# A change to a kernel

A Trainium2 kernel in Tile. Each change is traced through the code before it is run; then its result is given, and at the end why.

## The inputs

The reference program's inputs, by name, type and shape:

~~~text
x: float32 [16, 128, 1024]
ctx_4096: float32 [16, 128, 1024]
L0_xattn_Wq: float32 [1024, 1024]
L0_xattn_bq: float32 [1024]
L0_xattn_Wk: float32 [1024, 256]
L0_xattn_bk: float32 [256]
L0_xattn_Wv: float32 [1024, 256]
L0_xattn_bv: float32 [256]
L0_xattn_Wo: float32 [1024, 1024]
L0_xattn_bo: float32 [1024]
L0_ffn_kernel: bool [1024, 1024]
L0_ffn_scale: float32 []
~~~

## The kernel

This version passes the check below.

~~~python
import math
from contextlib import ExitStack
import concourse.bass as bass
import concourse.tile as tile
from concourse import mybir
from concourse.masks import make_identity
from concourse._compat import with_exitstack
FP = mybir.dt.float32
FR = mybir.dt.float32r
U8 = mybir.dt.uint8
AF = mybir.ActivationFunctionType
ALU = mybir.AluOpType
AX = mybir.AxisListType
PSUM = bass.MemoryType.PSUM
P = 128
EPS = 1e-5
FRACTION_EXC = 0.8
class Stream:
    def __init__(self):
        self.queue, self.events, self.now, self.n = [], [], 0.0, 0
    def add(self, *gens):
        self.queue.extend(gens)
    def later(self, us, fn):
        self.n += 1
        self.events.append((self.now + us, self.n, fn))
    def due(self):
        while self.events and min(self.events)[0] <= self.now:
            event = min(self.events)
            self.events.remove(event)
            self.now += event[2]() or 0.0
    def drain(self):
        while self.queue:
            self.due()
            try:
                self.now += next(self.queue[0])
            except StopIteration:
                self.queue.pop(0)
        while self.events:
            event = min(self.events)
            self.events.remove(event)
            self.now += event[2]() or 0.0
def mixed(dense, light):
    for us in dense:
        yield us
        yield next(light, 0.0)
    yield from light
@with_exitstack
def kernel_body(
    ctx: ExitStack,
    tc: tile.TileContext,
    x: bass.AP,
    key_value: bass.AP,
    Wq: bass.AP,
    bq: bass.AP,
    Wk: bass.AP,
    bk: bass.AP,
    Wv: bass.AP,
    bv: bass.AP,
    Wo: bass.AP,
    bo: bass.AP,
    ffn_w: bass.AP,
    ffn_scale: bass.AP,
    out: bass.AP,
):
    nc = tc.nc
    B, S, D = x.shape
    KV = Wk.shape[1]
    F = ffn_w.shape[1]
    HD = 32
    NG = D // KV
    NI = P // HD
    NA = KV // P
    NC = D // P
    GB = 2
    T = GB * S
    HALF = 512
    assert S == P and F == D and NG == NI and NC == NA * NG
    n_exc = round(D * FRACTION_EXC)
    w_inh = -FRACTION_EXC / (1.0 - FRACTION_EXC)
    scale = 1.0 / math.sqrt(HD)
    const = ctx.enter_context(tc.tile_pool(name="const", bufs=1))
    work = ctx.enter_context(tc.tile_pool(name="work", bufs=1))
    small = ctx.enter_context(tc.tile_pool(name="small", bufs=4))
    ps_mm = ctx.enter_context(tc.tile_pool(name="ps_mm", bufs=2, space=PSUM))
    ps_tp = ctx.enter_context(tc.tile_pool(name="ps_tp", bufs=2, space=PSUM))
    ps_sc = ctx.enter_context(tc.tile_pool(name="ps_sc", bufs=4, space=PSUM))
    ident = const.tile([P, P], FP, name="ident")
    make_identity(nc, ident)
    minus_half = const.tile([P, 1], FP, name="minus_half")
    nc.gpsimd.memset(minus_half, -0.5)
    wk_sb = const.tile([P, NC, KV], FP, name="wk_sb")
    wv_sb = const.tile([P, NC, KV], FP, name="wv_sb")
    wq_sb = const.tile([P, NA, NC, HALF], FP, name="wq_sb")
    wo_sb = const.tile([P, NA, NG, D], FP, name="wo_sb")
    wf_sb = const.tile([P, NC, F], FR, name="wf_sb")
    bqT = const.tile([P, NA, NG], FP, name="bqT")
    bkT = const.tile([P, NA], FP, name="bkT")
    bv_b = const.tile([P, KV], FP, name="bv_b")
    bo_b = const.tile([P, D], FP, name="bo_b")
    fscale = const.tile([P, 1], FP, name="fscale")
    xs, xns, cs = {}, {}, {}
    def load_ctx(b):
        c_t = work.tile([P, D], FP, tag="ctx", name=f"ctx{b}", bufs=2)
        nc.sync.dma_start(out=c_t, in_=key_value[b])
        cs[b] = c_t
    def load_x(b):
        x_t = work.tile([P, D], FP, tag="xn", name=f"xn{b}", bufs=2)
        nc.sync.dma_start(out=x_t, in_=x[b])
        xns[b] = x_t
    def load_residual(b):
        x_t = work.tile([P, D], FP, tag="x", name=f"x{b}", bufs=3)
        nc.sync.dma_start(out=x_t, in_=x[b])
        nc.gpsimd.tensor_add(x_t, x_t, bo_b)
        xs[b] = x_t
    load_ctx(0)
    nc.sync.dma_start(out=wk_sb, in_=Wk.rearrange("(c p) n -> p c n", p=P))
    load_ctx(1)
    nc.sync.dma_start(out=wv_sb, in_=Wv.rearrange("(c p) n -> p c n", p=P))
    load_x(0)
    load_x(1)
    nc.gpsimd.dma_start(out=bkT, in_=bk)
    nc.gpsimd.dma_start(out=bv_b, in_=bv.partition_broadcast(P))
    nc.gpsimd.dma_start(out=bqT, in_=bq.rearrange("p (a g) -> p a g", a=NA))
    nc.gpsimd.dma_start(out=bo_b, in_=bo.partition_broadcast(P))
    nc.gpsimd.dma_start(out=fscale, in_=ffn_scale.partition_broadcast(P))
    bqs = const.tile([P, NA, NG], FP, name="bqs")
    for a in range(NA):
        nc.sync.dma_start(
            out=wq_sb[:, a],
            in_=Wq.rearrange("(c p) n -> p c n", p=P)[:, :, a * HALF : (a + 1) * HALF],
        )
    for a in range(NA):
        nc.sync.dma_start(
            out=wo_sb[:, a], in_=Wo.rearrange("(a g p) n -> p a g n", g=NG, p=P)[:, a]
        )
    raws = []
    def load_ffn():
        fw = ffn_w.rearrange("(c p) n -> p c n", p=P)
        for h in range(2):
            raw = work.tile([P, NC // 2, F], U8, tag="x", name=f"raw{h}", bufs=3)
            nc.sync.dma_start(out=raw, in_=fw[:, h * NC // 2 : (h + 1) * NC // 2])
            raws.append(raw)
    def convert_ffn():
        row_w = const.tile([P, 1], FP, name="row_w")
        nc.gpsimd.memset(row_w, 1.0)
        nc.gpsimd.affine_select(
            out=row_w,
            in_=row_w,
            compare_op=ALU.is_ge,
            fill=w_inh,
            base=n_exc % P - 1,
            pattern=[[0, 1]],
            channel_multiplier=-1,
        )
        for c in range(NC):
            raw = raws[c // (NC // 2)][:, c % (NC // 2)]
            if (c + 1) * P <= n_exc:
                nc.gpsimd.tensor_copy(wf_sb[:, c], raw)
            elif c * P >= n_exc:
                nc.vector.tensor_scalar_mul(wf_sb[:, c], raw, w_inh)
            else:
                nc.vector.tensor_scalar_mul(wf_sb[:, c], raw, row_w)
    def half_stats(stats, src, k):
        nc.vector.bn_stats(stats[:, k], src[:, k * HALF : (k + 1) * HALF])
    def normalize(dst, src, stats, name):
        mv = small.tile([P, 2], FP, tag="mv", name=f"mv_{name}")
        nc.vector.bn_aggr(mv, stats)
        ve = small.tile([P, 1], FP, tag="ve", name=f"ve_{name}")
        nc.vector.tensor_scalar_add(ve, mv[:, 1:2], EPS)
        rstd = small.tile([P, 1], FP, tag="rstd", name=f"rs_{name}")
        nc.gpsimd.tensor_tensor(rstd, ve, minus_half, ALU.pow)
        nc.vector.tensor_scalar(dst, src, mv[:, 0:1], rstd, ALU.subtract, ALU.mult)
    def new_stats(name):
        return small.tile([P, D // HALF, 6], FP, tag="stats", name=f"st_{name}")
    def transpose_to(dst, src, cols, name):
        for h in range(NC // 4):
            tp = ps_tp.tile([P, 4, P], FP, tag="tp", name=f"tp_{name}_{h}")
            for j in range(4):
                c = 4 * h + j
                nc.tensor.transpose(tp[:, j], src[:, c * P : (c + 1) * P], ident)
            if h % 2 == 0:
                nc.scalar.copy(dst[:, 4 * h : 4 * h + 4, cols], tp)
            else:
                nc.vector.tensor_copy(dst[:, 4 * h : 4 * h + 4, cols], tp)
            yield 0.45
    def accumulate(mm, pairs):
        n = len(pairs)
        for k, (lhsT, rhs) in enumerate(pairs):
            nc.tensor.matmul(mm, lhsT=lhsT, rhs=rhs, start=k == 0, stop=k == n - 1)
            if k % 2 == 1 and k < n - 1:
                yield 2 * rhs.shape[-1] / 600
    cTs, xTs, kTs, vs, qTs = {}, {}, {}, {}, {}
    def prep_ctx(grp):
        cT = work.tile([P, NC, T], FP, tag="cT", name=f"cT{grp}", bufs=1)
        cTs[grp] = cT
        for j in range(GB):
            src = cs.pop(grp * GB + j)
            yield from transpose_to(cT, src, slice(j * S, (j + 1) * S), f"c{grp}_{j}")
    def norm_x(b):
        stats = new_stats(f"a{b}")
        for k in range(D // HALF):
            half_stats(stats, xns[b], k)
        normalize(xns[b], xns[b], stats, f"a{b}")
    def prep_x(grp):
        xTs[grp] = work.tile([P, NC, T], FP, tag="xT", name=f"xT{grp}", bufs=1)
        for j in range(GB):
            b = grp * GB + j
            yield from transpose_to(xTs[grp], xns.pop(b), slice(j * S, (j + 1) * S), f"x{b}")
    def prep_k(grp):
        kT = work.tile([P, NA, T], FP, tag="kT", name=f"kT{grp}", bufs=2)
        kTs[grp] = kT
        for a in range(NA):
            mm = ps_mm.tile([P, T], FP, tag="mm", name=f"k_{grp}_{a}")
            yield from accumulate(
                mm, [(wk_sb[:, c, a * P : (a + 1) * P], cTs[grp][:, c]) for c in range(NC)]
            )
            nc.scalar.activation(kT[:, a], mm, AF.Identity, bias=bkT[:, a : a + 1])
            yield 0.85
    def prep_v(grp):
        for j in range(GB):
            b = grp * GB + j
            v = work.tile([P, KV], FP, tag="v", name=f"v{b}", bufs=4)
            mm = ps_mm.tile([P, KV], FP, tag="mm", name=f"v_{b}")
            yield from accumulate(
                mm, [(cTs[grp][:, c, j * S : (j + 1) * S], wv_sb[:, c]) for c in range(NC)]
            )
            nc.vector.tensor_add(v, mm, bv_b)
            vs[b] = v
            yield 0.85
    def prep_q(grp, a):
        qT = work.tile([P, NG, T], FP, tag="qT", name=f"qT{grp}_{a}", bufs=2)
        qTs[grp, a] = qT
        for g in range(NG):
            mm = ps_mm.tile([P, T], FP, tag="mm", name=f"q_{grp}_{a}_{g}")
            yield from accumulate(
                mm, [(wq_sb[:, a, c, g * P : (g + 1) * P], xTs[grp][:, c]) for c in range(NC)]
            )
            if g % 2 == 0:
                nc.scalar.activation(
                    qT[:, g], mm, AF.Identity, bias=bqs[:, a, g : g + 1], scale=scale
                )
            else:
                nc.vector.tensor_scalar(
                    qT[:, g], mm, scale, bqs[:, a, g : g + 1], ALU.mult, ALU.add
                )
            yield 0.85
    yTs = {}
    def scores(b, a):
        grp, cols = b // GB, slice(b % GB * S, (b % GB + 1) * S)
        qT, kT = qTs[grp, a], kTs[grp]
        tiles = [ps_sc.tile([P, NG, S], FP, tag="sc", name=f"sc_{b}_{a}_{i}") for i in range(NI)]
        for g in range(NG):
            for i in range(NI):
                rows = slice(i * HD, (i + 1) * HD)
                nc.tensor.matmul(
                    tiles[i][:, g],
                    lhsT=qT[rows, g, cols],
                    rhs=kT[rows, a, cols],
                    start=True,
                    stop=True,
                )
        return tiles
    def exponentials(b, a, i, tile_):
        n = f"{b}_{a}_{i}"
        negm = small.tile([P, NG], FP, tag="negm", name=f"negm_{n}")
        nc.vector.tensor_reduce(negm, tile_, AX.X, ALU.max, negate=True)
        p = work.tile([P, NG, S], FP, tag="p", name=f"p_{n}", bufs=4)
        total = small.tile([P, NG], FP, tag="total", name=f"total_{n}")
        for g in range(NG):
            nc.scalar.activation(
                p[:, g],
                tile_[:, g],
                AF.Exp,
                bias=negm[:, g : g + 1],
                accum_out=total[:, g : g + 1],
            )
        return p, total
    def divide(b, a, i, p, total):
        inv = small.tile([P, NG], FP, tag="inv", name=f"inv_{b}_{a}_{i}")
        nc.vector.reciprocal(inv, total)
        nc.vector.tensor_mul(p, p, inv.unsqueeze(2).to_broadcast([P, NG, S]))
    def turn(b, a, i, p):
        tp = ps_tp.tile([P, NG, S], FP, tag="tp", name=f"tpp_{b}_{a}_{i}")
        for g in range(NG):
            nc.tensor.transpose(tp[:, g], p[:, g], ident)
        pt = work.tile([P, NG, S], FP, tag="pt", name=f"pt_{b}_{a}_{i}", bufs=4)
        if i % 2 == 0:
            nc.scalar.copy(pt, tp)
        else:
            nc.vector.tensor_copy(pt, tp)
        return pt
    def weighted(b, a, pts):
        mm = ps_mm.tile([P, NG, S], FP, tag="mm", name=f"av_{b}_{a}")
        for i in range(NI):
            h = a * NI + i
            nc.tensor.matmul(
                mm[i * HD : (i + 1) * HD],
                lhsT=vs[b][:, h * HD : (h + 1) * HD],
                rhs=pts[i],
                start=True,
                stop=True,
            )
        if a == 0:
            yTs[b] = work.tile([P, NA, NG, S], FP, tag="yT", name=f"yT{b}", bufs=1)
        nc.vector.tensor_copy(yTs[b][:, a], mm)
    x2Ts, x2ns = {}, {}
    def out_proj(b):
        yT, x_t = yTs.pop(b), xs[b]
        stats = new_stats(f"f{b}")
        for h in range(D // HALF):
            cut = slice(h * HALF, (h + 1) * HALF)
            mm = ps_mm.tile([P, HALF], FP, tag="mm", name=f"o_{b}_{h}")
            yield from accumulate(
                mm, [(yT[:, c // NG, c % NG], wo_sb[:, c // NG, c % NG, cut]) for c in range(NC)]
            )
            nc.vector.tensor_add(x_t[:, cut], mm, x_t[:, cut])
            half_stats(stats, x_t, h)
            yield 1.7
        x2n = work.tile([P, D], FP, tag="xn", name=f"x2n{b}", bufs=2)
        normalize(x2n, x_t, stats, f"f{b}")
        x2ns[b] = x2n
    def ffn_transpose(b):
        hi = work.tile([P, NC, S], FR, tag="x2h", name=f"x2h{b}", bufs=1)
        lo = work.tile([P, NC, S], FR, tag="x2l", name=f"x2l{b}", bufs=1)
        src = x2ns.pop(b)
        x2Ts[b] = (lo, hi)
        for h in range(NC // 4):
            tp = ps_tp.tile([P, 4, P], FP, tag="tp", name=f"tp_f{b}_{h}")
            for j in range(4):
                c = 4 * h + j
                nc.tensor.transpose(tp[:, j], src[:, c * P : (c + 1) * P], ident)
            cut = slice(4 * h, 4 * h + 4)
            nc.scalar.copy(hi[:, cut], tp)
            nc.vector.tensor_tensor(lo[:, cut], tp, hi[:, cut], ALU.subtract)
            yield 0.45
    def ffn(b):
        parts, x_t = x2Ts.pop(b), xs.pop(b)
        for h in range(F // HALF):
            cut = slice(h * HALF, (h + 1) * HALF)
            mm = ps_mm.tile([P, HALF], FP, tag="mm", name=f"f_{b}_{h}")
            pairs = [(part[:, c], wf_sb[:, c, cut]) for c in range(NC) for part in parts]
            for us in accumulate(mm, pairs):
                yield us / 4
            nc.vector.scalar_tensor_tensor(
                x_t[:, cut], mm, fscale, x_t[:, cut], ALU.mult, ALU.add
            )
            yield 0.43
        nc.gpsimd.dma_start(out=out[b], in_=x_t)
    with tc.manual_schedule():
        stream = Stream()
        stream.add(prep_ctx(0), prep_k(0))
        stream.drain()
        nc.vector.tensor_scalar_mul(bqs, bqT, scale)
        for j in range(GB):
            norm_x(j)
        stream.add(prep_v(0), prep_x(0), prep_q(0, 0))
        stream.drain()
        def attend(b, a):
            tiles = scores(b, a)
            stream.now += 1.2
            pts = [None] * NI
            for i in range(NI):
                at = 0.7 + 2.4 * i
                def first(i=i):
                    p, total = exponentials(b, a, i, tiles[i])
                    stream.later(2.3, lambda: divide(b, a, i, p, total))
                    def third():
                        pts[i] = turn(b, a, i, p)
                        return 0.45
                    stream.later(4.0, third)
                stream.later(at, first)
            return pts
        NGRP = B // GB
        order = [(b, a) for b in range(B) for a in range(NA)]
        for s, (b, a) in enumerate(order):
            pts = attend(b, a)
            grp, q = b // GB, b % GB * NA + a
            nxt = grp + 1
            more = nxt < NGRP
            if q == 0:
                light = iter(())
                if more:
                    load_ctx(nxt * GB)
                    load_ctx(nxt * GB + 1)
                    light = prep_ctx(nxt)
                if b == 0:
                    load_ffn()
                    stream.later(12.0, convert_ffn)
                load_residual(b)
                if b > 0:
                    stream.add(mixed(out_proj(b - 1), light), prep_q(grp, 1), ffn_transpose(b - 1))
                else:
                    stream.add(light, prep_q(grp, 1))
            elif q == 1:
                if b > 0:
                    stream.add(ffn(b - 1))
                if more:
                    stream.add(prep_k(nxt))
                    load_x(nxt * GB)
                    load_x(nxt * GB + 1)
                    stream.later(9.0, lambda b=nxt * GB: norm_x(b))
            elif q == 2:
                load_residual(b)
                if more:
                    norm_x(nxt * GB + 1)
                    stream.add(mixed(out_proj(b - 1), prep_x(nxt)), prep_v(nxt))
                else:
                    stream.add(out_proj(b - 1))
                stream.add(ffn_transpose(b - 1))
            else:
                stream.add(ffn(b - 1))
                if more:
                    stream.add(prep_q(nxt, 0))
            stream.drain()
            weighted(b, a, pts)
            stream.now += 1.0
        stream.add(out_proj(B - 1), ffn_transpose(B - 1), ffn(B - 1))
        stream.drain()
_INS = [
    "x",
    "ctx_4096",
    "L0_xattn_Wq",
    "L0_xattn_bq",
    "L0_xattn_Wk",
    "L0_xattn_bk",
    "L0_xattn_Wv",
    "L0_xattn_bv",
    "L0_xattn_Wo",
    "L0_xattn_bo",
    "L0_ffn_kernel",
    "L0_ffn_scale",
]
_OUTS = [((16, 128, 1024), "float32")]
def kernel(**inputs):
    import numpy as _np
    import concourse.bacc as _bacc
    import concourse.tile as _tile
    from concourse import mybir as _mybir
    from concourse.bass_utils import run_bass_kernel_spmd as _run
    nc = _bacc.Bacc("TRN2", target_bir_lowering=False, num_devices=1)
    arrays, args = {}, []
    for name in _INS:
        a = _np.ascontiguousarray(inputs[name])
        if name == "L0_xattn_Wq":
            a = _np.ascontiguousarray(a.reshape(1024, 2, 4, 4, 32).transpose(0, 1, 3, 2, 4)).reshape(1024, 1024)
        elif name == "L0_xattn_bq":
            a = _np.ascontiguousarray(a.reshape(2, 4, 4, 32).transpose(1, 3, 0, 2)).reshape(128, 8)
        elif name == "L0_xattn_bk":
            a = _np.ascontiguousarray(a.reshape(2, 128).transpose(1, 0))
        elif name == "L0_xattn_Wo":
            a = _np.ascontiguousarray(a.reshape(2, 4, 4, 32, 1024).transpose(0, 2, 1, 3, 4)).reshape(1024, 1024)
        arrays[f"in_{name}_dram"] = a
        args.append(nc.dram_tensor(f"in_{name}_dram", a.shape, _mybir.dt.from_np(a.dtype), kind="ExternalInput").ap())
    for i, (shape, dtype) in enumerate(_OUTS):
        dt = _mybir.dt.from_np(_np.dtype(dtype))
        args.append(nc.dram_tensor(f"out_{i}_dram", shape, dt, kind="ExternalOutput").ap())
    with _tile.TileContext(nc) as tc:
        kernel_body(tc, *args)
    r = _run(nc, [arrays], core_ids=[0])
    got = tuple(r.results[0][f"out_{i}_dram"] for i in range(len(_OUTS)))
    return got[0]
~~~

## The check

Each version is built for the chip and then run in the instruction-level simulator with its race detector on. The run must end, and the outputs must be finite and agree with the reference within bounds. A version can fail by a data race, a semaphore race, a deadlock, NaN or inf, wrong values, a read of memory that it has not written, or a refusal by the build. The simulator fills memory that was never written with NaN and refuses most reads of bytes that still belong to an earlier tile. Tile gives a tile its slot at its first write; tiles of one tag take their slots in the order in which the code first writes them, while other ready work may be reordered; a deadlock over slots is found when the kernel is built. The race detector takes semaphore waits and drains, with what follows from them, as order. Queue order serves between TensorE's matmuls and transposes, except in the row-tile case below; on another engine it does not order a compute instruction's write after an earlier compute instruction's read, whatever the distance. It also counts as data races, when nothing orders them, two engines on one PSUM bank and 32-partition quadrant, reads included; two matmuls from different row tiles of one tiling mode into one bank and quadrant; and two Pool instructions in which different Q7 cores both read or both write the same 16 partitions, the cores being counted from each operand's start partition. A wait on an engine's compute instruction covers its earlier compute instructions. Most reads of SBUF or PSUM bytes last written under another tensor's name are refused, padding included.

## Change 1, to the kernel above

~~~diff
--- before.py
+++ after.py
@@ -110,8 +110,13 @@
     def load_residual(b):
         x_t = work.tile([P, D], FP, tag="x", name=f"x{b}", bufs=3)
         nc.sync.dma_start(out=x_t, in_=x[b])
-        nc.gpsimd.tensor_add(x_t, x_t, bo_b)
         xs[b] = x_t
+        for k in range(4):
+            cut = slice(k * D // 4, (k + 1) * D // 4)
+            stream.later(
+                6.0 + 4.0 * k,
+                lambda cut=cut: nc.gpsimd.tensor_add(x_t[:, cut], x_t[:, cut], bo_b[:, cut]) and None,
+            )
     load_ctx(0)
     nc.sync.dma_start(out=wk_sb, in_=Wk.rearrange("(c p) n -> p c n", p=P))
     load_ctx(1)
@@ -172,17 +177,6 @@
         nc.vector.tensor_scalar(dst, src, mv[:, 0:1], rstd, ALU.subtract, ALU.mult)
     def new_stats(name):
         return small.tile([P, D // HALF, 6], FP, tag="stats", name=f"st_{name}")
-    def transpose_to(dst, src, cols, name):
-        for h in range(NC // 4):
-            tp = ps_tp.tile([P, 4, P], FP, tag="tp", name=f"tp_{name}_{h}")
-            for j in range(4):
-                c = 4 * h + j
-                nc.tensor.transpose(tp[:, j], src[:, c * P : (c + 1) * P], ident)
-            if h % 2 == 0:
-                nc.scalar.copy(dst[:, 4 * h : 4 * h + 4, cols], tp)
-            else:
-                nc.vector.tensor_copy(dst[:, 4 * h : 4 * h + 4, cols], tp)
-            yield 0.45
     def accumulate(mm, pairs):
         n = len(pairs)
         for k, (lhsT, rhs) in enumerate(pairs):
@@ -190,29 +184,42 @@
             if k % 2 == 1 and k < n - 1:
                 yield 2 * rhs.shape[-1] / 600
     cTs, xTs, kTs, vs, qTs = {}, {}, {}, {}, {}
+    HC = NC // 2
+    def turned(store, srcs, grp, h, name):
+        tT = work.tile([P, HC, T], FP, tag="tT", name=f"{name}T{grp}_{h}", bufs=3)
+        store[grp, h] = tT
+        for j in range(GB):
+            b = grp * GB + j
+            src = srcs.pop(b) if h == 1 else srcs[b]
+            tp = ps_tp.tile([P, HC, P], FP, tag="tp", name=f"tp_{name}{b}_{h}")
+            for c in range(HC):
+                at = (h * HC + c) * P
+                nc.tensor.transpose(tp[:, c], src[:, at : at + P], ident)
+            dst = tT[:, :, j * S : (j + 1) * S]
+            if j == 0:
+                nc.scalar.copy(dst, tp)
+            else:
+                nc.vector.tensor_copy(dst, tp)
+            yield 0.45
     def prep_ctx(grp):
-        cT = work.tile([P, NC, T], FP, tag="cT", name=f"cT{grp}", bufs=1)
-        cTs[grp] = cT
-        for j in range(GB):
-            src = cs.pop(grp * GB + j)
-            yield from transpose_to(cT, src, slice(j * S, (j + 1) * S), f"c{grp}_{j}")
+        for h in range(2):
+            yield from turned(cTs, cs, grp, h, "c")
+    def prep_x(grp, h):
+        yield from turned(xTs, xns, grp, h, "x")
+    def chunk(store, grp, c):
+        return store[grp, c // HC][:, c % HC]
     def norm_x(b):
         stats = new_stats(f"a{b}")
         for k in range(D // HALF):
             half_stats(stats, xns[b], k)
         normalize(xns[b], xns[b], stats, f"a{b}")
-    def prep_x(grp):
-        xTs[grp] = work.tile([P, NC, T], FP, tag="xT", name=f"xT{grp}", bufs=1)
-        for j in range(GB):
-            b = grp * GB + j
-            yield from transpose_to(xTs[grp], xns.pop(b), slice(j * S, (j + 1) * S), f"x{b}")
     def prep_k(grp):
         kT = work.tile([P, NA, T], FP, tag="kT", name=f"kT{grp}", bufs=2)
         kTs[grp] = kT
         for a in range(NA):
             mm = ps_mm.tile([P, T], FP, tag="mm", name=f"k_{grp}_{a}")
             yield from accumulate(
-                mm, [(wk_sb[:, c, a * P : (a + 1) * P], cTs[grp][:, c]) for c in range(NC)]
+                mm, [(wk_sb[:, c, a * P : (a + 1) * P], chunk(cTs, grp, c)) for c in range(NC)]
             )
             nc.scalar.activation(kT[:, a], mm, AF.Identity, bias=bkT[:, a : a + 1])
             yield 0.85
@@ -222,7 +229,7 @@
             v = work.tile([P, KV], FP, tag="v", name=f"v{b}", bufs=4)
             mm = ps_mm.tile([P, KV], FP, tag="mm", name=f"v_{b}")
             yield from accumulate(
-                mm, [(cTs[grp][:, c, j * S : (j + 1) * S], wv_sb[:, c]) for c in range(NC)]
+                mm, [(chunk(cTs, grp, c)[:, j * S : (j + 1) * S], wv_sb[:, c]) for c in range(NC)]
             )
             nc.vector.tensor_add(v, mm, bv_b)
             vs[b] = v
@@ -233,7 +240,7 @@
         for g in range(NG):
             mm = ps_mm.tile([P, T], FP, tag="mm", name=f"q_{grp}_{a}_{g}")
             yield from accumulate(
-                mm, [(wq_sb[:, a, c, g * P : (g + 1) * P], xTs[grp][:, c]) for c in range(NC)]
+                mm, [(wq_sb[:, a, c, g * P : (g + 1) * P], chunk(xTs, grp, c)) for c in range(NC)]
             )
             if g % 2 == 0:
                 nc.scalar.activation(
@@ -301,24 +308,25 @@
                 stop=True,
             )
         if a == 0:
-            yTs[b] = work.tile([P, NA, NG, S], FP, tag="yT", name=f"yT{b}", bufs=1)
+            yTs[b] = work.tile([P, NA, NG, S], FP, tag="yT", name=f"yT{b}", bufs=2)
         nc.vector.tensor_copy(yTs[b][:, a], mm)
-    x2Ts, x2ns = {}, {}
-    def out_proj(b):
-        yT, x_t = yTs.pop(b), xs[b]
-        stats = new_stats(f"f{b}")
-        for h in range(D // HALF):
-            cut = slice(h * HALF, (h + 1) * HALF)
-            mm = ps_mm.tile([P, HALF], FP, tag="mm", name=f"o_{b}_{h}")
-            yield from accumulate(
-                mm, [(yT[:, c // NG, c % NG], wo_sb[:, c // NG, c % NG, cut]) for c in range(NC)]
-            )
-            nc.vector.tensor_add(x_t[:, cut], mm, x_t[:, cut])
-            half_stats(stats, x_t, h)
-            yield 1.7
-        x2n = work.tile([P, D], FP, tag="xn", name=f"x2n{b}", bufs=2)
-        normalize(x2n, x_t, stats, f"f{b}")
-        x2ns[b] = x2n
+    x2Ts, x2ns, x2stats = {}, {}, {}
+    def out_proj(b, h):
+        yT, x_t = yTs[b], xs[b]
+        if h == 0:
+            x2stats[b] = new_stats(f"f{b}")
+        cut = slice(h * HALF, (h + 1) * HALF)
+        mm = ps_mm.tile([P, HALF], FP, tag="mm", name=f"o_{b}_{h}")
+        yield from accumulate(
+            mm, [(yT[:, c // NG, c % NG], wo_sb[:, c // NG, c % NG, cut]) for c in range(NC)]
+        )
+        nc.vector.tensor_add(x_t[:, cut], mm, x_t[:, cut])
+        stream.later(1.0, lambda: half_stats(x2stats[b], x_t, h) and None)
+        if h == 1:
+            x2n = work.tile([P, D], FP, tag="xn", name=f"x2n{b}", bufs=2)
+            x2ns[b] = x2n
+            stream.later(2.5, lambda: normalize(x2n, x_t, x2stats.pop(b), f"f{b}"))
+        yield 1.7
     def ffn_transpose(b):
         hi = work.tile([P, NC, S], FR, tag="x2h", name=f"x2h{b}", bufs=1)
         lo = work.tile([P, NC, S], FR, tag="x2l", name=f"x2l{b}", bufs=1)
@@ -346,6 +354,24 @@
             )
             yield 0.43
         nc.gpsimd.dma_start(out=out[b], in_=x_t)
+    def attend(b, a, length):
+        tiles = scores(b, a)
+        stream.now += 1.2
+        pts = [None] * NI
+        for i in range(NI):
+            def first(i=i):
+                p, total = exponentials(b, a, i, tiles[i])
+                stream.later(2.3, lambda: divide(b, a, i, p, total))
+                def third():
+                    pts[i] = turn(b, a, i, p)
+                    return 0.45
+                stream.later(length / 2 - 3.0, third)
+            stream.later(0.7 + 2.4 * i, first)
+        return pts
+    def chain(*gens):
+        for gen in gens:
+            yield from gen
+    nothing = iter(())
     with tc.manual_schedule():
         stream = Stream()
         stream.add(prep_ctx(0), prep_k(0))
@@ -353,68 +379,73 @@
         nc.vector.tensor_scalar_mul(bqs, bqT, scale)
         for j in range(GB):
             norm_x(j)
-        stream.add(prep_v(0), prep_x(0), prep_q(0, 0))
+        stream.add(prep_v(0), prep_x(0, 0), prep_x(0, 1), prep_q(0, 0))
         stream.drain()
-        def attend(b, a):
-            tiles = scores(b, a)
-            stream.now += 1.2
-            pts = [None] * NI
-            for i in range(NI):
-                at = 0.7 + 2.4 * i
-                def first(i=i):
-                    p, total = exponentials(b, a, i, tiles[i])
-                    stream.later(2.3, lambda: divide(b, a, i, p, total))
-                    def third():
-                        pts[i] = turn(b, a, i, p)
-                        return 0.45
-                    stream.later(4.0, third)
-                stream.later(at, first)
-            return pts
         NGRP = B // GB
-        order = [(b, a) for b in range(B) for a in range(NA)]
-        for s, (b, a) in enumerate(order):
-            pts = attend(b, a)
-            grp, q = b // GB, b % GB * NA + a
-            nxt = grp + 1
-            more = nxt < NGRP
-            if q == 0:
-                light = iter(())
-                if more:
-                    load_ctx(nxt * GB)
-                    load_ctx(nxt * GB + 1)
-                    light = prep_ctx(nxt)
-                if b == 0:
-                    load_ffn()
-                    stream.later(12.0, convert_ffn)
-                load_residual(b)
-                if b > 0:
-                    stream.add(mixed(out_proj(b - 1), light), prep_q(grp, 1), ffn_transpose(b - 1))
+        for grp in range(NGRP):
+            b0, b1, nxt = grp * GB, grp * GB + 1, grp + 1
+            p0, p1 = b0 - 2, b0 - 1
+            first, more = grp == 0, nxt < NGRP
+            for q in range(2 * NA):
+                b, a = grp * GB + q % GB, q // GB
+                pts = attend(b, a, 22.0 if more else 15.0)
+                if q == 0:
+                    if first:
+                        load_ffn()
+                        stream.later(12.0, convert_ffn)
+                        stream.add(prep_q(grp, 1))
+                    else:
+                        stream.add(
+                            out_proj(p0, 1),
+                            out_proj(p1, 0),
+                            mixed(out_proj(p1, 1), ffn_transpose(p0)),
+                        )
+                    if more:
+                        load_ctx(nxt * GB)
+                        load_ctx(nxt * GB + 1)
+                elif q == 1:
+                    if not first:
+                        stream.add(prep_q(grp, 1))
+                    light = prep_ctx(nxt) if more else nothing
+                    if not first and more:
+                        stream.add(mixed(ffn(p0), chain(ffn_transpose(p1), light)))
+                    elif first:
+                        stream.add(light, prep_k(nxt))
+                    load_residual(b0)
+                elif q == 2:
+                    if more:
+                        load_x(nxt * GB)
+                        load_x(nxt * GB + 1)
+                        stream.later(9.0, lambda: norm_x(nxt * GB))
+                        stream.later(15.0, lambda: norm_x(nxt * GB + 1))
+                        if not first:
+                            stream.add(prep_k(nxt))
+                        stream.add(prep_v(nxt))
+                        if not first:
+                            stream.add(ffn(p1))
+                    else:
+                        stream.add(mixed(ffn(p0), ffn_transpose(p1)), ffn(p1))
+                    if more:
+                        load_residual(b1)
+                elif more:
+                    stream.add(
+                        prep_x(nxt, 0),
+                        mixed(out_proj(b0, 0), prep_x(nxt, 1)),
+                        prep_q(nxt, 0),
+                    )
                 else:
-                    stream.add(light, prep_q(grp, 1))
-            elif q == 1:
-                if b > 0:
-                    stream.add(ffn(b - 1))
-                if more:
-                    stream.add(prep_k(nxt))
-                    load_x(nxt * GB)
-                    load_x(nxt * GB + 1)
-                    stream.later(9.0, lambda b=nxt * GB: norm_x(b))
-            elif q == 2:
-                load_residual(b)
-                if more:
-                    norm_x(nxt * GB + 1)
-                    stream.add(mixed(out_proj(b - 1), prep_x(nxt)), prep_v(nxt))
-                else:
-                    stream.add(out_proj(b - 1))
-                stream.add(ffn_transpose(b - 1))
-            else:
-                stream.add(ffn(b - 1))
-                if more:
-                    stream.add(prep_q(nxt, 0))
-            stream.drain()
-            weighted(b, a, pts)
-            stream.now += 1.0
-        stream.add(out_proj(B - 1), ffn_transpose(B - 1), ffn(B - 1))
+                    load_residual(b1)
+                    stream.add(out_proj(b0, 0), out_proj(b0, 1))
+                stream.drain()
+                weighted(b, a, pts)
+                stream.now += 1.0
+        stream.add(
+            out_proj(b1, 0),
+            mixed(out_proj(b1, 1), ffn_transpose(b0)),
+            ffn(b0),
+            ffn_transpose(b1),
+            ffn(b1),
+        )
         stream.drain()
 _INS = [
     "x",
~~~

### Trace

1. Hunks in order.
- `load_residual`: the single Pool add of `bo_b` becomes four quarter adds scheduled with `stream.later` at 6, 10, 14 and 18 us (tag "x", bufs=3).
- `transpose_to` is removed. `turned` fills half tiles `[P, 4, 256]` under one tag "tT", bufs=3, for both context and x, with PSUM tag "tp". `chunk` indexes them for K, V and Q.
- `prep_x` gains a half index.
- "yT" goes from bufs=1 to 2.
- `out_proj` is split by half. Its statistics and normalize become events (tags "stats", "xn").
- `attend` moves out and takes a length; `chain` and `nothing` are new.
- The main loop is rewritten: q runs (b0,0), (b1,0), (b0,1), (b1,1), and ffn work is paired through `mixed`.

2. Space. The old cT and xT are 8 x 256 x 4 = 8192 bytes each, 16384 together. The new tT takes 3 x 4096 = 12288, and yT grows by 4096. The net change is zero.

3. Do the quarter adds fall after a reader of the residual? `drain` empties `events` before each quarter ends. x0 is loaded at q1 of group 0, and `out_proj(b0, 0)` comes at q3. x15 is loaded at q3 of the last group, and its projection follows that drain. The Pool operands are SBUF fp32. The lambda ends in `and None`, so `event[2]() or 0.0` adds zero. Closed.

4. Tag "x", three slots, first writes in order raw0, raw1, x0, x1, x2, x3.
- x1 (group 0, q2) takes raw0's slot; `convert_ffn` was an event drained in q0.
- x2 (group 1, q1) takes raw1's.
- x3 (group 1, q2) takes x0's; `ffn(0)` and its output DMA are emitted in group 1 q1.
- x4 (group 2, q1) takes x1's; `ffn(1)` is in group 1 q2.
- Last group: x14 at q1 takes x11's (`ffn(11)` in group 6 q2), and x15 at q3 takes x12's (`ffn(12)` at q2).

Every release precedes the new write in the code.

5. Tag "tT", three slots. c0_0, c0_1 and x0_0 fill them. x0_1 reuses c0_0 after `prep_v(0)`. c1_0 reuses c0_1. c1_1 reuses x0_0, whose last reader `prep_q(0, 1)` is in q0. x1_0 reuses x0_1, and x1_1 (q3) reuses c1_0 after `prep_v(1)` in q2. In later groups `prep_q(grp, 1)` is queued ahead of the `mixed` that holds `prep_ctx`. All four `[:, c]` chunks and both j columns are written before use. Closed.

6. yT, xn and stats. In group 1, yT2 and yT3 are first written by `weighted` after q0 and after q1, while `out_proj(p0, 1)` and both halves of p1 have been emitted in q0. x2n of p0 and p1 are written in q0, over xn tiles last read by `prep_x` in q3. x2n(p0) is written 2.5 us after `out_proj(p0, 1)`, and `out_proj(p1, 0)` advances about 6.8 us before `ffn_transpose(p0)` starts. `stats` for b0 stays open from q3 to the next q0 with four slots, and only p1's is written in between. Closed.

7. Does `third` fire before `divide`? It fires at 22/2 - 3 = 8.0 or 15/2 - 3 = 4.5 us, against 2.3. No. The four p and pt tiles fit bufs=4.

8. Tags "x2h" and "x2l". The context lines keep `work.tile([P, NC, S], FR, tag="x2h", name=f"x2h{b}", bufs=1)` and the same for "x2l": one slot each. Before the change each `ffn_transpose(b)` came wholly after `ffn(b - 1)`. Now group 1 q0 runs `ffn_transpose(p0)` (x2h0, x2l0), and q1 queues `mixed(ffn(p0), chain(ffn_transpose(p1), light))`. Can x2h1 get its slot?

`mixed` draws one step of `ffn(0)`, then one of the light chain. The first step of `ffn(0)` allocates f_0_0 and emits the matmuls k=0 and 1 (chunk 0, lo and hi), then yields. The first light step emits four transposes into tp_f1_0, then `nc.scalar.copy(hi[:, cut], tp)` into x2h1. x2h0 is still to be read by k=3 onwards of h=0 and by all of h=1, 16 pairs per half. Those matmuls stand later in the code. x2h1 therefore waits for a release that depends on matmuls coming after it.

9. Could the engines get past that under the written order? ACT stops at the copy, and DVE at `nc.vector.tensor_tensor(lo[:, cut], tp, hi[:, cut], ALU.subtract)`, which reads hi and needs x2l0's slot. PE proceeds. The second light step fills tp_f1_1, the other "tp" buffer (bufs=2). The third light step is the first of `prep_ctx(2)`, needing a third "tp" tile, hence tp_f1_0 released by those same ACT and DVE instructions. `ffn(0)` has seven yields inside each half plus one after it, so the third light step follows k=5 of h=0. PE waits there with k=6 to 15 and all of h=1 behind it. The cycle is: PE transpose, tp release, hi copy, x2h0 release, later PE matmul. The Trainium skill states that TensorE matmuls start and complete in program order and that ScalarE and VectorE are strict FIFO, so nothing steps around it.

10. Does reordering rescue it? The block is `with tc.manual_schedule()`, whose kernel fixes its interleaving by hand; the printed lines do not show the builder moving the later matmuls ahead. That is the only escape, and the slot dependence itself stands.

11. Remaining places. The last group's `mixed(ffn(p0), ffn_transpose(p1))` at q2 repeats the x2h/x2l conflict. The final tail places `ffn(b0)` wholly before `ffn_transpose(b1)`, which is sound. kT2 at group 1 q2 reuses kT0, last read in group 0 q3. qT1_1 reuses qT0_1 after its q3 scores.

12. Weighing. Everything else closes. The single x2h/x2l slot, claimed again while its previous tile has most of its reads still to come, is met in group 1 q1 on the written order. A deadlock over slots, found while building, is expected before any data comparison.

Verdict before the run: it deadlocks (chance of passing: 6 in 100).

### Result

The version deadlocked.

~~~text
DeadlockException: Deadlock detected!
Tile x2h1_1212 (needed by I-1219, InstTensorCopy from kernel.py::341) is waiting for a slot of tag 'x2h' of pool 'work' (bufs=1); all of that tag's slots are held by x2h0_1039.
Tile tpp_3_0_3_1230 (needed by I-1231, InstMatmult from kernel.py::292) is waiting for a slot of tag 'tp' of pool 'ps_tp' (bufs=2); all of that tag's slots are held by tp_f1_0_1214, tp_f1_1_1223.
Tile x3_1327 (needed by I-1328, InstDMACopy from kernel.py::112) is waiting for a slot of tag 'x' of pool 'work' (bufs=3); all of that tag's slots are held by x0_450, x1_606, x2_1098.
If the tiles on a line above must be live at the same time, raise bufs= for their tag or give some of them another tag.
  line 488, in kernel: with _tile.TileContext(nc) as tc:
~~~

## Trying a fix

Steps 8 and 9 found this: x2h1_1212 waits on x2h0_1039, tag 'x2h', bufs=1; the blocked 'tp' and 'x' lines follow. Step 11 names the last group's repeat. Space for second x2h/x2l buffers is lacking, so both mixes must put `ffn(p0)` wholly before `ffn_transpose(p1)`.

~~~diff
--- before.py
+++ after.py
@@ -409,5 +409,5 @@
                     light = prep_ctx(nxt) if more else nothing
                     if not first and more:
-                        stream.add(mixed(ffn(p0), chain(ffn_transpose(p1), light)))
+                        stream.add(mixed(ffn(p0), light), ffn_transpose(p1))
                     elif first:
                         stream.add(light, prep_k(nxt))
@@ -425,5 +425,5 @@
                             stream.add(ffn(p1))
                     else:
-                        stream.add(mixed(ffn(p0), ffn_transpose(p1)), ffn(p1))
+                        stream.add(ffn(p0), ffn_transpose(p1), ffn(p1))
                     if more:
                         load_residual(b1)
~~~

Every read of x2h and x2l for p0 now stands before their next write, with no added space. `prep_ctx` still mixes with `ffn(p0)`, after `prep_q(grp, 1)` has released its tT slots. The transposes still end in q1, before `load_x` in q2 reclaims xn. Tags x, yT and qT also release in code order. What remains is a race or slot conflict that the deadlock hid; the recount finds none. Chance of passing: 88 in 100.

The patched version passed the check.

The patched version passed the check and was not run on a chip. The patch cures the fault and keeps `mixed(ffn(p0), light)`, but gives up the overlap of `ffn_transpose(p1)` with `ffn(p0)`; `chain` is left unused. No run tested either edit alone, or the lack of space. "the blocked 'tp' and 'x' lines follow" is false of 'tp': that wait is a link of the cycle.

## Why change 1 failed

The deciding rule is in the code: tag "x2h" has `bufs=1`, so its next tile gets the slot only after the last reader of the tile before it. The first step of `ffn(0)` issues one of the 16 matmuls that read the old tile; the other 15 came after the new write. Of those 15, 14 stand in the PE queue behind a transpose that waits for a "tp" slot, and both "tp" tiles are held until the stalled copies and subtractions have read them. Before the change, `ffn(b - 1)` was queued and drained before `ffn_transpose(b)`, which kept the two apart.

On a chip. The build stops while the instructions are being ordered, so no program exists and nothing reaches a chip.

The trace in hindsight. The forecast was right. Step 8 decided it. Step 9 has the right cycle but the wrong blocked tile: "The third light step is the first of `prep_ctx(2)`, needing a third "tp" tile". The message gives tpp_3_0_3, an attention transpose fired as an event, as the waiter. "PE waits there with k=6 to 15" is therefore false too: by the numbers in the message, tpp_3_0_3_1230 comes directly after the second light step (tp_f1_1_1223, four transposes, the copy and the subtraction), so k=4 to 15 stand behind it. In step 6, "only p1's is written in between" is false: by the stream's delays the normalize of p0 is emitted before the first statistics of p1, so no `stats` tile is written in between, and the step's conclusion stands. Step 10 left open whether the builder reorders; the result shows that the builder did not get past it. Step 11's second fault, `mixed(ffn(p0), ffn_transpose(p1))` in the last group, was not reached in the failing build; the patched version has the two in sequence.

To carry over. When a change interleaves two generators, check every tag, whatever its `bufs`, in which one generator writes a new tile into a slot that the other has still to read. It is a deadlock when those reads queue behind an instruction that waits, directly or through other tiles, on that write. Include event-driven tiles when asking which tile blocks the in-order engine.
